# A change to a kernel

A Trainium2 kernel in raw Bass. Each change is traced through the code before it is run; then its result is given, and at the end why.

## The inputs

From the reference program:

~~~python
kernel_name = 'mk_gps_d2_gnn_r8_ed2c9f'
~~~

The reference program's inputs, by name, type and shape:

~~~text
x: float32 [1250, 512]
src: int32 [40000]
dst: int32 [40000]
L0_gnn_gamma: float32 [3, 512]
L0_gnn_beta: float32 [3, 512]
L0_gnn_W: float32 [3, 512, 512]
L0_gnn_b: float32 [3, 512]
L0_mix_Wqkv: float32 [512, 1536]
L0_mix_Wout: float32 [512, 512]
L0_mix_bout: float32 [512]
L0_ffn_gate_w: float32 [16, 512]
L0_ffn_re_w1: float32 [16, 512, 256]
L0_ffn_re_b1: float32 [16, 256]
L0_ffn_re_w2: float32 [16, 256, 512]
L0_ffn_re_b2: float32 [16, 512]
L0_ffn_se_w1: float32 [2, 512, 256]
L0_ffn_se_b1: float32 [2, 256]
L0_ffn_se_w2: float32 [2, 256, 512]
L0_ffn_se_b2: float32 [2, 512]
L1_gnn_W1: float32 [512, 1024]
L1_gnn_a_src1: float32 [4, 256]
L1_gnn_a_dst1: float32 [4, 256]
L1_gnn_b1: float32 [1024]
L1_gnn_W2: float32 [1024, 1024]
L1_gnn_a_src2: float32 [4, 256]
L1_gnn_a_dst2: float32 [4, 256]
L1_gnn_b2: float32 [1024]
L1_gnn_Wfc: float32 [1024, 512]
L1_gnn_bfc: float32 [512]
L1_mix_Wqkv: float32 [1536, 512]
L1_mix_temperature: float32 [8, 1, 1]
L1_mix_Wproj: float32 [512, 512]
L1_mix_bproj: float32 [512]
L1_ffn_gate_w: float32 [512, 16]
L1_ffn_gate_b: float32 [16]
L1_ffn_shared_w1: float32 [512, 768]
L1_ffn_shared_b1: float32 [768]
L1_ffn_shared_w2: float32 [384, 512]
L1_ffn_shared_b2: float32 [512]
L1_ffn_shared_act: float32 [5]
L1_ffn_expert_w1: float32 [16, 512, 768]
L1_ffn_expert_b1: float32 [16, 768]
L1_ffn_expert_w2: float32 [16, 384, 512]
L1_ffn_expert_b2: float32 [16, 512]
L1_ffn_expert_act: float32 [16, 5]
~~~

## The kernel

This version passes the check below. Parts that the changes do not touch are left out, as marked.

~~~python
from contextlib import ExitStack
import concourse.bass as bass
import numpy as np
from concourse import mybir
from concourse.alu_op_type import AluOpType as ALU
ACT = mybir.ActivationFunctionType
AX_X = mybir.AxisListType.X
F32 = mybir.dt.float32
F16 = mybir.dt.float16
BF16 = mybir.dt.bfloat16
I32 = mybir.dt.int32
U16 = mybir.dt.uint16
P = 128
NODES = 1250
TS = 125
NT = NODES // TS
D = 512
KT = D // P
CHUNKS = [(0, 500), (500, 500), (1000, 250)]
# ... lines 20 to 23 left out
GROUP = 4
# ... lines 25 to 32 stand in the diff
    return (top * NODES + NE * (slots - 1)) // slots
HEADS = 4
HC = 256
class Arena:
    def __init__(self, whole, start, end):
        self.whole, self.at, self.end = whole, start, end
    def take(self, words, parts=P):
        a = self.at
        self.at += words
        assert self.at <= self.end, (self.at, self.end)
        return self.whole[0:parts, a:a + words]
# ... lines 44 to 48 left out
    def sem(name):
        taken.append(nc.alloc_semaphore(name=f"{name}_{stage}"))
        return taken[-1]
# ... lines 52 to 59 left out
def bcast_mid(ap, n):
    return ap.unsqueeze(1).to_broadcast([ap.shape[0], n, ap.shape[1]])
def bcast_last(ap, n):
    return ap.unsqueeze(2).to_broadcast([ap.shape[0], ap.shape[1], n])
def stage_setup(nc, st, x):
    with ExitStack() as ctx:
        sem = stage_semaphores(nc, ctx)
        x_loaded, zeroed = sem("x_loaded"), sem("zeroed")
        block = ctx.enter_context(nc.Block())
        @block.sync
        def _(sp):
            sp.dma_start(st.res3, x.rearrange("(t p) d -> p t d", p=TS)).then_inc(x_loaded, 16)
            sp.wait_ge(x_loaded, 16)
# ... lines 73 to 88 stand in the diff
        def _(dve):
# ... lines 90 to 96 left out
def stage_layernorm(nc, st, ar, kept=None):
    stats = ar.take(NT * 6, TS).rearrange("p (t s) -> p t s", s=6)
    moments = ar.take(NT * 2, TS).rearrange("p (t s) -> p t s", s=2)
    std, rstd, shift = (ar.take(NT, TS) for _ in range(3))
    NB = 3 if kept is None else NT
    normed = ar.take(3 * D, TS).rearrange("p (b d) -> p b d", b=3) if kept is None else kept
    with ExitStack() as ctx:
        sem = stage_semaphores(nc, ctx)
# ... lines 105 to 109 left out
        def _(dve):
# ... lines 111 to 116 left out
            dve.reciprocal(rstd, std).then_inc(rstd_ready, 1)
# ... lines 118 to 121 left out
            dve.wait_ge(rstd_ready, 2)
# ... lines 123 to 129 stand in the diff
            for t in range(NT):
# ... lines 131 to 145 left out
def stage_mix(nc, st, ar, wqkv, wout, bout, temperature=None):
# ... lines 147 to 166 left out
        sem = stage_semaphores(nc, ctx)
        w_loaded, wo_loaded, b_loaded, t_loaded, raw_loaded = (
            sem("w_loaded"), sem("wo_loaded"), sem("b_loaded"), sem("t_loaded"),
            [sem(f"raw_loaded{b}") for b in range(RAWS)])
# ... lines 171 to 392 left out
    rows = ar.take(2 * NODES, TS).rearrange("p (b n) -> p b n", b=2)
# ... lines 394 to 397 left out
        sem = stage_semaphores(nc, ctx)
        edges_loaded, nodes_ready, ends_ready = sem("edges_loaded"), sem("nodes_ready"), sem("ends_ready")
        edges_turned, least_ready, step, bound_ready = (
            sem("edges_turned"), sem("least_ready"), sem("step"), sem("bound_ready"))
        iota_ready, zeros_ready, hot_ready, hot_free = (
            sem("iota_ready"), sem("zeros_ready"), sem("hot_ready"), sem("hot_free"))
        rows_summed, rows_copied, rows_turned, counts_placed = (
            sem("rows_summed"), sem("rows_copied"), sem("rows_turned"), sem("counts_placed"))
# ... lines 406 to 570 left out
def stage_graph(nc, st, ar, gamma, beta, weights, bias):
# ... lines 572 to 586 left out
    X = st.turned
    fc = [(f, c) for f in range(KT) for c in range(3)]
    with ExitStack() as ctx:
        sem = stage_semaphores(nc, ctx)
        w_loaded, w_used, par_loaded = sem("w_loaded"), sem("w_used"), sem("par_loaded")
        step, deg_ready, root_ready, diag_ready, row_spread, row_ready = (
            sem("step"), sem("deg_ready"), sem("root_ready"), sem("diag_ready"), sem("row_spread"), sem("row_ready"))
# ... lines 594 to 597 left out
        final_turned, added, par_turned, own_set, own_free = (
            sem("final_turned"), sem("added"), sem("par_turned"), sem("own_set"), sem("own_free"))
# ... lines 600 to 743 left out
    top, shared, shared_weight, swiglu = 4, 2, 0.5, False
    slots, early = P, 3
    ff, blocks, w1_cols = 256, 2, 256
    gate_w, gate_b = "L0_ffn_gate_w", None
    w1, b1, w2, b2 = "L0_ffn_re_w1", "L0_ffn_re_b1", "L0_ffn_re_w2", "L0_ffn_re_b2"
    sw1, sb1, sw2, sb2 = "L0_ffn_se_w1", "L0_ffn_se_b1", "L0_ffn_se_w2", "L0_ffn_se_b2"
class L1_EXPERTS:
    top, shared, shared_weight, swiglu = 2, 1, 1.0, True
    slots, early = P, 1
    ff, blocks, w1_cols = 384, 3, 768
    gate_w, gate_b = "L1_ffn_gate_w", "L1_ffn_gate_b"
    w1, b1, w2, b2 = "L1_ffn_expert_w1", "L1_ffn_expert_b1", "L1_ffn_expert_w2", "L1_ffn_expert_b2"
    sw1, sb1, sw2, sb2 = "L1_ffn_shared_w1", "L1_ffn_shared_b1", "L1_ffn_shared_w2", "L1_ffn_shared_b2"
    act, sact = "L1_ffn_expert_act", "L1_ffn_shared_act"
def load_expert(sp, rt, kind, ins, e):
    if e:
        sp.wait_ge(rt.w1_loaded, 32 * e)
    w1, w2, b1 = rt.slot_parts(rt.ring[:, RING_EXPERTS - 1 - e % RING_EXPERTS, :])
# ... lines 762 to 766 left out
def stage_experts(nc, st, ar, kind, ins, kept, out=None):
    total = NE + kind.shared
    rt = State()
    rt.most_pairs = most_pairs(kind)
    W, F = kind.w1_cols, kind.blocks
    SLOT = KT * W + F * D + W
    rt.ring = ar.whole[:, ar.end - RING_EXPERTS * SLOT:ar.end].rearrange("p (r n) -> p r n", r=RING_EXPERTS)
    rt.slot_parts = lambda slot: (slot[:, 0:KT * W].rearrange("p (k n) -> p k n", k=KT),
                                  slot[:, KT * W:KT * W + F * D].rearrange("p (f n) -> p f n", f=F),
# ... lines 776 to 798 stand in the diff
    combine, bias1, act5, clamps = rt.combine, rt.bias1, rt.act5, rt.clamps
    w1, w2 = rt.shared_w1, rt.shared_w2
    comb = combine.rearrange("p (t e) -> p t e", t=NT)
    gw_rows = ar.take(D, NE)
    gw = ar.take(KT * NE).rearrange("p (k e) -> p k e", k=KT)
# ... lines 804 to 814 stand in the diff
    SLOTS, MAX_PAIRS = kind.slots, rt.most_pairs
    LEVELS = -(-NODES // SLOTS)
    levels = ar.take(LEVELS, TS)
    over = ar.take(NE * LEVELS, TS).rearrange("p (e m) -> p e m", e=NE)
    steps, ends_a, ends_b, base = (ar.take(NE, TS) for _ in range(4))
    step_no, ended = ar.take(2 * MAX_PAIRS, TS), ar.take(2 * MAX_PAIRS * NE, TS)
# ... lines 821 to 824 left out
    slot_f = ar.take(kind.top * NT, TS).rearrange("p (k t) -> p k t", k=kind.top)
# ... lines 826 to 833 stand in the diff
    NU = len(units)
    if SW:
# ... lines 836 to 839 left out
        b1g = bias1.rearrange("p (m x) -> p m x", m=2)
    else:
# ... lines 842 to 847 stand in the diff
        gw_loaded, gb_loaded, b_loaded, act_loaded, gw_turned, gw_placed = (
            sem("gw_loaded"), sem("gb_loaded"), sem("b_loaded"), sem("act_loaded"), sem("gw_turned"), sem("gw_placed"))
        logits_made, logits_placed, logits_ready = sem("logits_made"), sem("logits_placed"), sem("logits_ready")
# ... lines 851 to 860 stand in the diff
        block = ctx.enter_context(nc.Block())
        @block.sync
        def _(sp):
            if kind.gate_b:
                sp.dma_start(gw, ins[kind.gate_w].rearrange("(k p) e -> p k e", p=P)).then_inc(gw_loaded, 16)
                sp.dma_start(gb, ins[kind.gate_b].unsqueeze(0).to_broadcast([TS, NE])).then_inc(gb_loaded, 16)
                sp.dma_start(act5[:, 0:NE * 5].rearrange("p (o x) -> p o x", o=1),
                             ins[kind.act].rearrange("e a -> (e a)").unsqueeze(0).unsqueeze(0)
                             .to_broadcast([P, 1, NE * 5])).then_inc(act_loaded, 16)
                sp.dma_start(act5[:, NE * 5:],
# ... lines 871 to 879 stand in the diff
                sp.dma_start(w1[n], s1[n].rearrange("(k p) n -> p k n", p=P)).then_inc(w1_loaded[n], 16)
            for n in range(kind.shared):
                sp.dma_start(w2[n], s2[n].rearrange("(k p) n -> p k n", p=P)).then_inc(w2_loaded, 16)
# ... lines 883 to 890 stand in the diff
        @block.gpsimd
        def _(pool):
            pool.memset(comb[:, :, NE:total], kind.shared_weight).then_inc(shared_set, 1)
# ... lines 894 to 910 stand in the diff
# ... lines 911 to 921 left out
            for t in range(NT):
                pe.wait_ge(logits_placed, t // 4 + 1)
# ... lines 924 to 930 stand in the diff
                    last = pe.transpose(st.bank[4][:, m * NB:(m + 1) * NB], halves[:, m, :], st.ident[0:NB, 0:NB])
# ... lines 932 to 953 left out
            for t in range(NT):
                c, at = t // 4, (t % 4) * TS
                last = pe.transpose(st.bank[1 + c][0:total, at:at + TS], comb[:, t, :], st.ident[0:TS, 0:TS])
            last.then_inc(comb_turned, 1)
            pe.wait_ge(w2_loaded, 16 * (kind.shared + 2))
# ... lines 959 to 965 stand in the diff
                bank = st.bank[DOWN[t % len(DOWN)]]
                for n in range(kind.shared):
# ... lines 968 to 973 left out
        def _(act):
# ... lines 975 to 993 left out
            for m, (n, c, f) in enumerate(units):
                c0, cn = CHUNKS[c]
                act.wait_ge(up_ready, m + 1)
                if SW:
                    if m == 0:
# ... lines 999 to 1005 stand in the diff
                                   bias=b1g[:, 1, col:col + 1]).then_inc(up_taken, 1)
# ... lines 1007 to 1013 stand in the diff
                    act.nop().then_inc(up_taken, 1)
                    if m == COUNT_AFTER:
                        act.wait_ge(soft, 5)
                        act.activation(logits, logits, ACT.Exp).then_inc(exp_ready, 1)
# ... lines 1018 to 1024 left out
        def find_places(dve):
            done = [0]
            def link(ins):
                done[0] += 1
# ... lines 1029 to 1035 stand in the diff
            for t in range(NT):
                link(dve.tensor_tensor(run[:, t + 1, :], run[:, t, :], per_tile[:, t, :], ALU.add))
# ... lines 1038 to 1045 left out
            link(dve.tensor_scalar(base, base, float(SLOTS), None, ALU.mult))
            link(dve.tensor_tensor(place_f, within, run[:, 0:NT, :], ALU.add))
# ... lines 1048 to 1059 stand in the diff
            link(dve.tensor_copy(rt.expert_of, expert_f))
# ... lines 1061 to 1079 left out
        def _(dve):
# ... lines 1081 to 1105 left out
            dve.tensor_tensor(probs, logits, bcast_last(top1, NE), ALU.subtract).then_inc(step, 1)
            dve.wait_ge(exp_ready, 1)
            dve.tensor_reduce(total_p, probs, AX_X, ALU.add).then_inc(step, 1)
            dve.wait_ge(step, 3)
            dve.reciprocal(total_p, total_p).then_inc(step, 1)
# ... lines 1111 to 1145 stand in the diff
            if SW:
                dve.wait_ge(clamp_step, 5)
# ... lines 1148 to 1156 left out
                def mix(m):
# ... lines 1158 to 1165 left out
                    dve.scalar_tensor_tensor(out=hid[n][:, f, c0:c0 + cn], in0=U, scalar=own[:, 2:3], in1=S,
                                             op0=ALU.add, op1=ALU.mult).then_inc(hid_ready, 1)
                for m in range(NU):
                    clip(m)
# ... lines 1170 to 1176 stand in the diff
                                         op0=ALU.mult, op1=ALU.add).then_inc(down_added, 1)
def stage_attention(nc, st, ar, ins):
    slots_w = ar.take(5 * NT * ONCOL, TS)
    st.slots = slots_w.rearrange("p (s t d) -> p s t d", s=5, t=NT)
    region = ar.take(2 * NT * (NODES // 2))
    rows = ar.take(4 * NODES)
    st.turned = rows.rearrange("p (k n) -> p k n", k=KT)
    spare = ar.take(2 * NODES)
    st.brow = ar.take(HEADS * HC, TS)
    diag = ar.take(8 * TS, TS).rearrange("p (b n) -> p b n", b=2)
    small = [ar.take(NT * HEADS, TS).rearrange("p (t h) -> p t h", t=NT) for _ in range(6)]
    st.top_own, st.top_all, st.top_col, st.top_diag = (
        ar.take(HEADS, TS), ar.take(HEADS, TS), ar.take(1, HEADS), ar.take(HEADS, HEADS))
# ... lines 1190 to 1196 left out
    at = 8 * HEADS * HC
# ... lines 1198 to 1211 left out
        sem = stage_semaphores(nc, ctx)
# ... lines 1213 to 1230 left out
            def turn(t):
                if t >= 2:
                    pe.wait_ge(tile_placed, 2 * (t - 1))
                for k in range(8):
                    last = turn_tile(pe, st, t, k, st.bank[4 + 2 * (t % 2) + k // 4], (k % 4) * TS)
                    if k % 4 == 3:
                        last.then_inc(tile_turned, 1)
# ... lines 1238 to 1300 left out
        sem = stage_semaphores(nc, ctx)
# ... lines 1302 to 1440 left out
        sem = stage_semaphores(nc, ctx)
        w_loaded, b_loaded, res_biased = sem("w_loaded"), sem("b_loaded"), sem("res_biased")
# ... lines 1443 to 1455 left out
            def turn(t):
                if t >= 2:
                    pe.wait_ge(tile_placed, 2 * (t - 1))
                for k in range(8):
                    last = turn_tile(pe, st, t, k, st.bank[4 + 2 * (t % 2) + k // 4], (k % 4) * TS)
                    if k % 4 == 3:
                        last.then_inc(tile_turned, 1)
# ... lines 1463 to 1491 left out
def stage_routed(nc, st, ar, kind, ins, rt, out):
    F, W, SW = kind.blocks, kind.w1_cols, kind.swiglu
    R = RING_EXPERTS
# ... lines 1495 to 1512 stand in the diff
        clamps = rt.clamps.rearrange("p (m x) -> p m x", m=2)
        gate, up, sig = ([ar.take(F * P) for _ in range(2)] for _ in range(3))
    UP = [[0, 1], [2, 3]] if SW else [[0], [2]]
# ... lines 1516 to 1530 stand in the diff
            return eng.value_load(rt.pairs[0:1, 0:1], min_val=1, max_val=rt.most_pairs - 1)
# ... lines 1532 to 1535 left out
        sums = rt.sums
        @block.sync
        def _(sp):
# ... lines 1539 to 1544 left out
            sp.wait_ge(all_added, 1)
            if out is None:
                sp.dma_start(st.res3, sums[1:NODES + 1, :].rearrange("(t p) d -> p t d", p=TS)).then_inc(sums_read, 16)
            else:
                sp.dma_start(out, sums[1:NODES + 1, :]).then_inc(sums_read, 16)
# ... lines 1550 to 1582 stand in the diff
                for b in (1, 0):
                    tile(i, i * 2 + (2 - b), b)
# ... lines 1585 to 1590 stand in the diff
            def turn(g, b, loads):
                pe.wait_ge(rows_loaded[b], loads)
                pe.wait_ge(xt_placed, g + 1)
                for k in range(KT):
                    last = pe.transpose(st.bank[XT][:, k * P:(k + 1) * P], rows[b][:, k * P:(k + 1) * P], st.ident)
                last.then_inc(rows_turned, 1)
# ... lines 1597 to 1627 left out
            more = more_pairs(pe)
# ... lines 1629 to 1639 left out
            turn_hidden(g, 1)
# ... lines 1641 to 1648 stand in the diff
            def squash(g, b):
# ... lines 1650 to 1652 left out
                else:
# ... lines 1654 to 1671 stand in the diff
                for b in (1, 0):
                    g = i * 2 + (2 - b)
# ... lines 1674 to 1703 stand in the diff
                    dve.wait_ge(up_ready, g * PARTS + (h + 1))
# ... lines 1705 to 1707 left out
                own.then_inc(up_biased, 1)
            def swiglu(g, b):
# ... lines 1710 to 1722 left out
                dve.scalar_tensor_tensor(out=hid[b], in0=up[b], scalar=own_act[b][:, 2:3], in1=sig[b],
# ... lines 1724 to 1730 stand in the diff
            if SW:
                swiglu(0, 0)
            more = more_pairs(dve)
            with dve.Fori(0, more) as i:
                for b in (1, 0):
                    g = i * 2 + (2 - b)
                    bias(g, b)
# ... lines 1738 to 1748 stand in the diff
        whole = ctx.enter_context(nc.sbuf_tensor("arena", [P, words], F32))
        st = State()
        st.bank = [ctx.enter_context(nc.psum_tensor(f"bank{i}", [P, 512], F32)) for i in range(8)]
        st.bank = [b[:, :] for b in st.bank]
        held = Arena(whole, 0, DYN)
        st.res3 = held.take(NT * D, TS).rearrange("p (t d) -> p t d", d=D)
# ... lines 1755 to 1771 stand in the diff
        st.counts_words = ar.take(NT * NODES, TS)
        st.counts = st.counts_words.rearrange("p (t n) -> p t n", t=NT)
        st.turned = ar.take(KT * NODES).rearrange("p (k n) -> p k n", k=KT)
# ... lines 1775 to 1779 left out
        st.in_deg, st.out_deg = own.take(NT, TS), own.take(NT, TS)
        stage_adjacency(nc, st, Arena(whole, own.at, words), ins["src"], ins["dst"])
        stage_graph(nc, st, Arena(whole, own.at, words), ins["L0_gnn_gamma"], ins["L0_gnn_beta"],
# ... lines 1783 to 1789 stand in the diff
        own.take(5 * NT * ONCOL + 2 * NT * (NODES // 2))
        st.turned = own.take(KT * NODES).rearrange("p (k n) -> p k n", k=KT)
        free = SplitArena(whole, [(DYN, own.at - KT * NODES), (own.at, words)])
        stage_layernorm(nc, st, Arena(whole, own.at, words))
        stage_mix(nc, st, free, ins["L1_mix_Wqkv"], ins["L1_mix_Wproj"],
                  ins["L1_mix_bproj"], ins["L1_mix_temperature"])
# ... lines 1796 to 1802 stand in the diff
    def __init__(self, whole, ranges):
        self.parts = [Arena(whole, a, b) for a, b in ranges]
    def take(self, words, parts=P):
        for a in self.parts:
            if a.at + words <= a.end:
                return a.take(words, parts)
        raise AssertionError("no room")
# ... lines 1810 to 1822 left out
~~~

## The check

Each version is built for the chip and then run in the instruction-level simulator with its race detector on. The run must end, and the outputs must be finite and agree with the reference within bounds. A version can fail by a data race, a semaphore race, a deadlock, NaN or inf, wrong values, a read of memory that it has not written, or a refusal by the build. The simulator fills memory that was never written with NaN and refuses most reads of bytes that still belong to an earlier tile.

## Change 1, to the kernel above

~~~diff
--- before.py
+++ after.py
@@ -25,8 +25,9 @@
 EPS = 1e-5
 ONCOL = 257
 NE = 16
-ROW = 532
+ROW = D + NE
 RING_EXPERTS = 3
+AHEAD = 4
 def most_pairs(kind):
     return (routed_steps(kind.top, kind.slots) + 1) // 2
 def routed_steps(top, slots):
@@ -73,16 +74,12 @@
         @block.gpsimd
         def _(pool):
             pool.memset(st.ident, 0.0).then_inc(zeroed, 1)
-            pool.memset(st.tri, 0.0).then_inc(zeroed, 1)
             pool.memset(st.before, 0.0).then_inc(zeroed, 1)
-            pool.wait_ge(zeroed, 3)
+            pool.wait_ge(zeroed, 2)
             pool.affine_select(out=st.before, in_=st.before, compare_op=ALU.is_ge, fill=1.0,
                                base=0, pattern=[[-1, TS]], channel_multiplier=1)
             pool.affine_select(out=st.ident, in_=st.ident, compare_op=ALU.not_equal, fill=1.0,
                                base=0, pattern=[[-1, P]], channel_multiplier=1)
-            tri = st.tri.rearrange("p (e j) -> p e j", j=16)
-            pool.affine_select(out=tri, in_=tri, compare_op=ALU.is_ge, fill=1.0,
-                               base=0, pattern=[[-1, 16], [1, 16]], channel_multiplier=0)
             pool.iota(st.iota16, pattern=[[1, NODES]], base=0, channel_multiplier=0,
                       allow_small_or_imprecise_dtypes=True)
         @block.vector
@@ -123,7 +120,7 @@
             for t in range(NT):
                 if t >= NB:
                     dve.wait_ge(turned_ready, t - 2)
-                dve.tensor_scalar(normed[:, t % NB, 0:D], st.res3[:, t, :], rstd[:, t:t + 1],
+                dve.tensor_scalar(normed[:, t % NB, :], st.res3[:, t, :], rstd[:, t:t + 1],
                                   shift[:, t:t + 1], ALU.mult, ALU.add).then_inc(normed_ready, 1)
         @block.tensor
         def _(pe):
@@ -776,23 +773,25 @@
                                   slot[:, KT * W + F * D:SLOT])
     rt.w1_loaded, rt.w2_loaded, rt.sums_set = (
         nc.alloc_semaphore(name=f"{what}_{kind.top}") for what in ("w1_loaded", "w2_loaded", "sums_set"))
-    rt.routed, rt.sums = st.routed[0 if out is None else 1], st.sums
+    rt.table, rt.sums = st.table, st.sums
     rt.combine = ar.take(NT * total, TS)
-    rt.bias1 = ar.take(total * kind.w1_cols // P)
+    rt.bias1 = ar.take(kind.shared * kind.w1_cols // P)
     rt.act5 = ar.take(total * 5) if kind.swiglu else None
     rt.clamps = ar.take(total * 4) if kind.swiglu else None
-    rt.place = ar.take(kind.top * NT, TS).bitcast(I32).rearrange("p (k t) -> p k t", k=kind.top)
+    rt.row_of = ar.take((2 * rt.most_pairs + AHEAD) * 2).bitcast(I32).rearrange("p (g w) -> p g w", w=2)
+    rt.first_rows = ar.take(2).bitcast(I32)
+    rt.gather_rows = [ar.take(ROW) for _ in range(2)]
+    rt.rows_loaded = [nc.alloc_semaphore(name=f"rows_loaded{b}_{kind.top}") for b in range(2)]
     rt.expert_of, rt.ring_of = (ar.take(2 * rt.most_pairs, TS).bitcast(I32) for _ in range(2))
     rt.done_by = ar.take(NE, TS).bitcast(I32)
     rt.landed_by = [ar.take(2 * rt.most_pairs, TS).bitcast(I32) for _ in range(2)]
     rt.pairs = ar.take(1, TS).bitcast(I32)
-    rt.scattered = nc.alloc_semaphore(name=f"scattered_{kind.top}")
     rt.rows = kept
     own = ar if out is None else Arena(ar.whole, *st.counts16_at)
     rt.shared_w1 = [own.take(KT * kind.w1_cols).rearrange("p (k n) -> p k n", k=KT) for _ in range(kind.shared)]
     rt.shared_w2 = [own.take(kind.blocks * D).rearrange("p (f n) -> p f n", f=kind.blocks) for _ in range(kind.shared)]
     stage_front(nc, st, Arena(ar.whole, ar.at, ar.end - kind.early * SLOT), kind, ins, rt)
-    stage_routed(nc, st, SplitArena(ar.whole, [(DYN, DYN + KT * NODES + NT * ROW), (ar.at, ar.end - RING_EXPERTS * SLOT)]),
+    stage_routed(nc, st, SplitArena(ar.whole, [(DYN, DYN + KT * NODES + NT * D), (ar.at, ar.end - RING_EXPERTS * SLOT)]),
                  kind, ins, rt, out)
 def stage_front(nc, st, ar, kind, ins, rt):
     total, F, SW = NE + kind.shared, kind.blocks, kind.swiglu
@@ -804,11 +803,22 @@
     gb = ar.take(NE, TS)
     logits, probs, picked = (ar.take(NT * NE, TS).rearrange("p (t e) -> p t e", t=NT) for _ in range(3))
     top1, total_p = ar.take(NT, TS), ar.take(NT, TS)
-    above, equal = (ar.take(NT * NE * NE, TS).rearrange("p (t e j) -> p t e j", t=NT, e=NE) for _ in range(2))
     comb_t = ar.take(NODES, total)
     logits_t = comb_t[0:NE, :]
     grid = lambda: ar.take(NT * NE, TS).rearrange("p (t e) -> p t e", t=NT)
-    rank, place_f, pick = grid(), grid(), grid()
+    left, place_f, pick, desc = grid(), grid(), grid(), grid()
+    chosen = [grid() for _ in range(kind.top)]
+    best, best_desc = ar.take(NT, TS), ar.take(NT, TS)
+    TILES = 2 * rt.most_pairs
+    lanes = ar.take(P, TS)
+    token = ar.take(2 * NT, TS).rearrange("p (w t) -> p w t", w=2)
+    tile_f, lane_f = (ar.take(kind.top * NT, TS).rearrange("p (k t) -> p k t", k=kind.top) for _ in range(2))
+    is_lane = ar.take(kind.top * NT * P // 2, TS).bitcast(BF16).rearrange("p (k t n) -> p k t n", k=kind.top, t=NT)
+    is_tile = ar.take(NT * TILES, TS).rearrange("p (t n) -> p t n", t=NT)
+    of_tile = ar.take(kind.top * NT * TILES, TS).bitcast(BF16).rearrange("p (k t w n) -> p k t w n", k=kind.top, t=NT, w=2)
+    from_row, to_row, no_token = ar.take(TILES), ar.take(TILES), ar.take(TILES)
+    spare_row = ar.take(1)
+    first_rows = rt.first_rows
     mask_flat = ar.take(NT * NE, TS)
     mask = mask_flat.rearrange("p (t e) -> p t e", t=NT)
     run = ar.take((NT + 1) * NE, TS).rearrange("p (t e) -> p t e", t=NT + 1)
@@ -826,8 +836,8 @@
     b2 = ar.take(D, total)
     brow_w = 2 * P if SW else P
     per = kind.w1_cols // brow_w
-    b1_rows = ar.take(brow_w, total * per)
-    NB = total * per
+    NB = kind.shared * per
+    b1_rows = ar.take(brow_w, NB)
     exps = ar.take(total * 2).rearrange("p (e m) -> p e m", m=2) if SW else None
     hid = [ar.take(F * NODES).rearrange("p (f n) -> p f n", f=F) for _ in range(kind.shared)]
     units = [(n, c, f) for n in range(kind.shared) for c in range(len(CHUNKS)) for f in range(F)]
@@ -842,6 +852,7 @@
         UP = [(1,), (2,), (3,)]
     COUNT_AFTER = 2 if SW else 4
     DOWN = [4, 5, 6, 7]
+    ROWS_AT = 3
     TAKES = len(UP[0])
     with ExitStack() as ctx:
         sem = stage_semaphores(nc, ctx)
@@ -851,10 +862,12 @@
         b1_turned, b1_placed, step, exp_ready, comb_ready = (
             sem("b1_turned"), sem("b1_placed"), sem("step"), sem("exp_ready"), sem("comb_ready"))
         shared_set, comb_turned, comb_placed = sem("shared_set"), sem("comb_turned"), sem("comb_placed")
-        soft, clamp_step, chain = sem("soft"), sem("clamp_step"), sem("chain")
+        soft, clamp_step, chain, ranked = sem("soft"), sem("clamp_step"), sem("chain"), sem("ranked")
         w1_loaded, w2_loaded = [sem(f"w1_loaded{n}") for n in range(kind.shared)], sem("w2_loaded")
-        counted, counts_used, iotas_ready, mask_ready, slots_known = (
-            sem("counted"), sem("counts_used"), sem("iotas_ready"), sem("mask_ready"), sem("slots_known"))
+        counted, counts_used, iotas_ready, mask_ready = (
+            sem("counted"), sem("counts_used"), sem("iotas_ready"), sem("mask_ready"))
+        table_set, marks_ready, rows_found, rows_known, first_copied, knowing = (
+            sem("table_set"), sem("marks_ready"), sem("rows_found"), sem("rows_known"), sem("first_copied"), sem("knowing"))
         up_ready, up_taken, hid_ready = sem("up_ready"), sem("up_taken"), sem("hid_ready")
         gate_ready, up_clipped, sig_ready, mixed = sem("gate_ready"), sem("up_clipped"), sem("sig_ready"), sem("mixed")
         down_ready, down_added = sem("down_ready"), sem("down_added")
@@ -871,9 +884,8 @@
                              ins[kind.sact].unsqueeze(0).to_broadcast([P, 5])).then_inc(act_loaded, 16)
             else:
                 sp.dma_start(gw_rows, ins[kind.gate_w]).then_inc(gw_loaded, 16)
-            sp.dma_start(b1_rows[0:NE * per, :], ins[kind.b1].rearrange("e (f n) -> (e f) n", n=brow_w)).then_inc(b_loaded, 16)
             sb1 = ins[kind.sb1].rearrange("(f n) -> f n", n=brow_w) if SW else ins[kind.sb1].rearrange("e (f n) -> (e f) n", n=brow_w)
-            sp.dma_start(b1_rows[NE * per:NB, :], sb1).then_inc(b_loaded, 16)
+            sp.dma_start(b1_rows, sb1).then_inc(b_loaded, 16)
             s1 = [ins[kind.sw1]] if SW else [ins[kind.sw1][n] for n in range(kind.shared)]
             s2 = [ins[kind.sw2]] if SW else [ins[kind.sw2][n] for n in range(kind.shared)]
             for n in range(kind.shared):
@@ -883,8 +895,12 @@
             sp.dma_start(b2[0:NE, :], ins[kind.b2]).then_inc(w2_loaded, 16)
             sb2 = ins[kind.sb2].unsqueeze(0) if SW else ins[kind.sb2]
             sp.dma_start(b2[NE:total, :], sb2).then_inc(w2_loaded, 16)
+            sp.dma_start(rt.table[1:NODES + 1, 0:D].rearrange("(t p) d -> p t d", p=TS), rt.rows).then_inc(table_set, 16)
             for e in range(kind.early):
                 load_expert(sp, rt, kind, ins, e)
+            sp.wait_ge(comb_ready, 1)
+            sp.dma_start(rt.table[1:NODES + 1, D:ROW].rearrange("(t p) e -> p t e", p=TS),
+                         comb[:, :, 0:NE]).then_inc(table_set, 16)
             for t in range(NT):
                 sp.wait_ge(down_added, t + 1)
                 sp.dma_start(rt.sums[1 + t * TS:1 + (t + 1) * TS, :], st.res3[:, t, :]).then_inc(rt.sums_set, 16)
@@ -894,17 +910,26 @@
             for out, by in ((levels, SLOTS), (step_no, 1), (even, 2)):
                 pool.iota(out, pattern=[[by, out.shape[1]]], base=0, channel_multiplier=0,
                           allow_small_or_imprecise_dtypes=True).then_inc(iotas_ready, 1)
-            pool.iota(rt.rows[:, :, D], pattern=[[TS, NT]], base=1, channel_multiplier=1,
+            pool.iota(lanes, pattern=[[1, P]], base=0, channel_multiplier=0,
                       allow_small_or_imprecise_dtypes=True).then_inc(iotas_ready, 1)
-            pool.wait_ge(iotas_ready, 4)
-            pool.wait_ge(slots_known, 1)
-            pool.wait_ge(st.routed_zeroed, 16 * len(st.made_rows))
-            for k in range(kind.top):
-                for t in range(NT):
-                    pool.indirect_dma_start(
-                        out=rt.routed, out_offset=bass.IndirectOffsetOnAxis(
-                            ap=rt.place[:, k, t:t + 1].bitcast(mybir.dt.uint32), axis=0),
-                        in_=rt.rows[:, t, :], in_offset=None).then_inc(rt.scattered, 16)
+            pool.iota(desc, pattern=[[0, NT], [-1, NE]], base=NE, channel_multiplier=0,
+                      allow_small_or_imprecise_dtypes=True).then_inc(iotas_ready, 1)
+            pool.iota(token[:, 0, :], pattern=[[1, NT]], base=1, channel_multiplier=0,
+                      allow_small_or_imprecise_dtypes=True).then_inc(iotas_ready, 1)
+            pool.iota(token[:, 1, :], pattern=[[0, NT]], base=0, channel_multiplier=1,
+                      allow_small_or_imprecise_dtypes=True).then_inc(iotas_ready, 1)
+            pool.iota(spare_row, pattern=[[0, 1]], base=NODES + 1, channel_multiplier=1,
+                      allow_small_or_imprecise_dtypes=True).then_inc(iotas_ready, 1)
+            pool.wait_ge(rows_known, 1)
+            pool.wait_ge(table_set, 32)
+            for b in range(2):
+                pool.tensor_copy(first_rows[:, b:b + 1], rt.row_of[:, b, 1:2]).then_inc(first_copied, 1)
+            pool.wait_ge(first_copied, 2)
+            for b in range(2):
+                pool.indirect_dma_start(
+                    out=rt.gather_rows[b], out_offset=None, in_=rt.table,
+                    in_offset=bass.IndirectOffsetOnAxis(ap=first_rows[:, b:b + 1].bitcast(mybir.dt.uint32), axis=0)
+                    ).then_inc(rt.rows_loaded[b], 16)
         @block.tensor
         def _(pe):
             pe.wait_ge(gw_loaded, 16)
@@ -924,7 +949,7 @@
                 last = pe.transpose(st.bank[0][0:TS, t * NE:(t + 1) * NE], logits_t[:, t * TS:(t + 1) * TS],
                                     st.ident[0:NE, 0:NE])
             last.then_inc(logits_ready, 1)
-            pe.wait_ge(b_loaded, 32)
+            pe.wait_ge(b_loaded, 16)
             if SW:
                 halves = b1_rows.rearrange("p (n m) -> p m n", m=2)
                 for m in range(2):
@@ -959,7 +984,17 @@
             pe.wait_ge(counts_used, 1)
             pe.wait_ge(b1_placed, 1)
             pe.wait_ge(comb_placed, 3)
-            for t in range(NT):
+            def find_rows():
+                pe.wait_ge(marks_ready, 1)
+                for k in range(kind.top):
+                    for t in range(NT):
+                        last = pe.matmul(st.bank[0][:, 0:2 * TILES], is_lane[:, k, t, :],
+                                         of_tile[:, k, t].rearrange("p w n -> p (w n)"),
+                                         start=(k == 0 and t == 0), stop=(k == kind.top - 1 and t == NT - 1))
+                last.then_inc(rows_found, 1)
+            for t in range(NT):
+                if t == ROWS_AT:
+                    find_rows()
                 pe.wait_ge(hid_ready, NU - F * (2 - t // 4))
                 if t >= len(DOWN):
                     pe.wait_ge(down_added, t - len(DOWN) + 1)
@@ -999,7 +1034,7 @@
                         act.wait_ge(act_loaded, 32)
                     if m >= RING:
                         act.wait_ge(hid_ready, m - RING + 1)
-                    col = NE * F + f
+                    col = f
                     act.activation(gate[:, m % RING, 0:cn], st.bank[UP[m % 2][0]][:, 0:cn], ACT.Identity,
                                    bias=b1g[:, 0, col:col + 1]).then_inc(up_taken, 1)
                     act.activation(up[:, m % RING, 0:cn], st.bank[UP[m % 2][1]][:, 0:cn], ACT.Identity,
@@ -1007,7 +1042,7 @@
                     if m >= RING - 1:
                         sigmoid(m - RING + 1)
                 else:
-                    col = (NE + n) * F + f
+                    col = n * F + f
                     act.activation(hid[n][:, f, c0:c0 + cn], st.bank[UP[m % 3][0]][:, 0:cn], ACT.Gelu,
                                    bias=bias1[:, col:col + 1]).then_inc(hid_ready, 1)
                     act.wait_ge(hid_ready, m + 1)
@@ -1029,7 +1064,6 @@
                 ins.then_inc(chain, 1)
                 dve.wait_ge(chain, done[0])
             dve.wait_ge(counted, 1)
-            dve.wait_ge(iotas_ready, 4)
             per_tile = st.bank[7][0:TS, 0:NT * NE].rearrange("p (t e) -> p t e", t=NT)
             within = st.bank[6][0:TS, 0:NT * NE].rearrange("p (t e) -> p t e", t=NT)
             link(dve.memset(run[:, 0, :], 0.0))
@@ -1048,12 +1082,18 @@
             dve.nop().then_inc(counts_used, 1)
             link(dve.tensor_tensor(place_f, place_f, bcast_mid(base, NT), ALU.add))
             for k in range(kind.top):
-                link(dve.scalar_tensor_tensor(out=pick, in0=rank, scalar=float(k), in1=place_f,
-                                              op0=ALU.is_equal, op1=ALU.mult))
+                link(dve.tensor_tensor(pick, chosen[k], place_f, ALU.mult))
                 link(dve.tensor_reduce(slot_f[:, k, :], pick, AX_X, ALU.add))
-            link(dve.tensor_copy(rt.place, slot_f))
-            link(dve.tensor_copy(rt.rows[:, :, D + 1:D + 1 + NE], comb[:, :, 0:NE]))
-            dve.nop().then_inc(slots_known, 1)
+            link(dve.tensor_scalar(tile_f, slot_f, 1.0 / P, 8388608.0 - 0.5 + 0.5 / P, ALU.mult, ALU.add))
+            link(dve.tensor_scalar(tile_f, tile_f, -8388608.0, None, ALU.add))
+            link(dve.scalar_tensor_tensor(out=lane_f, in0=tile_f, scalar=-float(P), in1=slot_f,
+                                          op0=ALU.mult, op1=ALU.add))
+            for k in range(kind.top):
+                link(dve.tensor_tensor(is_lane[:, k], bcast_mid(lanes, NT), bcast_last(lane_f[:, k, :], P), ALU.is_equal))
+                link(dve.tensor_tensor(is_tile, bcast_mid(step_no, NT), bcast_last(tile_f[:, k, :], TILES), ALU.is_equal))
+                for w in range(2):
+                    link(dve.tensor_tensor(of_tile[:, k, :, w, :], is_tile, bcast_last(token[:, w, :], TILES), ALU.mult))
+            dve.nop().then_inc(marks_ready, 1)
             link(dve.tensor_tensor(ended, bcast_last(step_no, NE), bcast_mid(ends, 2 * MAX_PAIRS), ALU.is_ge))
             link(dve.tensor_reduce(expert_f, ended, AX_X, ALU.add))
             link(dve.tensor_scalar(expert_f, expert_f, float(NE - 1), None, ALU.min))
@@ -1111,35 +1151,38 @@
             dve.wait_ge(step, 4)
             dve.tensor_tensor(probs, probs, bcast_last(total_p, NE), ALU.mult).then_inc(step, 1)
             dve.wait_ge(step, 5)
-            this = probs.unsqueeze(3).to_broadcast([TS, NT, NE, NE])
-            that = probs.unsqueeze(2).to_broadcast([TS, NT, NE, NE])
-            dve.tensor_tensor(above, that, this, ALU.is_gt).then_inc(step, 1)
-            dve.tensor_tensor(equal, that, this, ALU.is_equal).then_inc(step, 1)
-            dve.wait_ge(step, 7)
-            tri = st.tri.rearrange("p (e j) -> p e j", j=NE).unsqueeze(1).to_broadcast([TS, NT, NE, NE])
-            dve.tensor_tensor(equal, equal, tri, ALU.mult).then_inc(step, 1)
-            dve.wait_ge(step, 8)
-            dve.tensor_tensor(above, above, equal, ALU.add).then_inc(step, 1)
-            dve.wait_ge(step, 9)
-            dve.tensor_reduce(rank, above, AX_X, ALU.add).then_inc(step, 1)
-            dve.wait_ge(step, 10)
-            dve.tensor_scalar(mask, rank, float(kind.top), None, ALU.is_lt).then_inc(mask_ready, 1)
-            dve.tensor_scalar(picked, rank, float(kind.top), None, ALU.is_lt).then_inc(soft, 1)
+            dve.wait_ge(iotas_ready, 8)
+            turns = [0]
+            def turn(ins):
+                turns[0] += 1
+                ins.then_inc(ranked, 1)
+                dve.wait_ge(ranked, turns[0])
+            for k in range(kind.top):
+                now = left if k else probs
+                turn(dve.tensor_reduce(best, now, AX_X, ALU.max))
+                if k == 0:
+                    turn(dve.tensor_copy(top1, best))
+                turn(dve.tensor_tensor(pick, now, bcast_last(best, NE), ALU.is_equal))
+                turn(dve.tensor_tensor(pick, pick, desc, ALU.mult))
+                turn(dve.tensor_reduce(best_desc, pick, AX_X, ALU.max))
+                turn(dve.tensor_tensor(chosen[k], pick, bcast_last(best_desc, NE), ALU.is_equal))
+                turn(dve.scalar_tensor_tensor(out=left, in0=chosen[k], scalar=-4.0, in1=now,
+                                              op0=ALU.mult, op1=ALU.add))
+            dve.tensor_scalar(mask, left, -1.0, None, ALU.is_lt).then_inc(mask_ready, 1)
+            dve.tensor_scalar(picked, left, -1.0, None, ALU.is_lt).then_inc(soft, 1)
             if SW:
                 dve.wait_ge(soft, 2)
                 dve.tensor_tensor(picked, picked, probs, ALU.mult).then_inc(soft, 1)
                 dve.wait_ge(soft, 3)
             else:
-                dve.tensor_reduce(top1, probs, AX_X, ALU.max).then_inc(soft, 1)
-                dve.wait_ge(soft, 3)
-                dve.tensor_tensor(logits, probs, bcast_last(top1, NE), ALU.subtract).then_inc(soft, 2)
+                dve.tensor_tensor(logits, probs, bcast_last(top1, NE), ALU.subtract).then_inc(soft, 3)
                 dve.wait_ge(exp_ready, 2)
                 dve.tensor_tensor(picked, picked, logits, ALU.mult).then_inc(soft, 1)
                 dve.wait_ge(soft, 6)
             dve.tensor_reduce(total_p, picked, AX_X, ALU.add).then_inc(step, 1)
-            dve.wait_ge(step, 11)
+            dve.wait_ge(step, 6)
             dve.reciprocal(total_p, total_p).then_inc(step, 1)
-            dve.wait_ge(step, 12)
+            dve.wait_ge(step, 7)
             dve.tensor_tensor(comb[:, :, 0:NE], picked, bcast_last(total_p, NE), ALU.mult).then_inc(comb_ready, 1)
             dve.wait_ge(comb_ready, 1)
             find_places(dve)
@@ -1170,7 +1213,28 @@
                     if m >= 1:
                         mix(m - 1)
                 mix(NU - 1)
-            for t in range(NT):
+            def know_rows():
+                found = st.bank[0][:, 0:2 * TILES].rearrange("p (w n) -> p w n", w=2)
+                dve.wait_ge(rows_found, 1)
+                known = [0]
+                def link(ins):
+                    known[0] += 1
+                    ins.then_inc(knowing, 1)
+                    dve.wait_ge(knowing, known[0])
+                link(dve.tensor_scalar(no_token, found[:, 0, :], 0.5, None, ALU.is_lt))
+                link(dve.tensor_scalar(from_row, found[:, 0, :], float(TS), 1.0 - TS, ALU.mult, ALU.add))
+                link(dve.tensor_tensor(from_row, from_row, found[:, 1, :], ALU.add))
+                link(dve.tensor_scalar(from_row, from_row, 0.0, None, ALU.max))
+                link(dve.scalar_tensor_tensor(out=to_row, in0=no_token, scalar=spare_row, in1=from_row,
+                                              op0=ALU.mult, op1=ALU.add))
+                link(dve.memset(rt.row_of[:, 0:AHEAD, 0:1], 0))
+                link(dve.memset(rt.row_of[:, TILES:TILES + AHEAD, 1:2], 0))
+                link(dve.tensor_copy(rt.row_of[:, AHEAD:AHEAD + TILES, 0], to_row))
+                link(dve.tensor_copy(rt.row_of[:, 0:TILES, 1], from_row))
+                dve.nop().then_inc(rows_known, 1)
+            for t in range(NT):
+                if t == ROWS_AT + 2:
+                    know_rows()
                 dve.wait_ge(down_ready, t + 1)
                 dve.scalar_tensor_tensor(out=st.res3[:, t, :], in0=st.bank[DOWN[t % len(DOWN)]][0:TS, :],
                                          scalar=kind.shared_weight, in1=st.res3[:, t, :],
@@ -1495,18 +1559,16 @@
     TILES = 2 * rt.most_pairs
     PARTS = 2 if SW else 1
     WP = W // PARTS
-    rows = [ar.take(ROW) for _ in range(2)]
+    rows, rows_loaded = rt.gather_rows, rt.rows_loaded
     xt = [ar.take(KT * P).rearrange("p (k n) -> p k n", k=KT) for _ in range(2)]
     W2_AT, B1_AT = KT * W, KT * W + F * D
     biased = [ar.take(W) for _ in range(2)]
+    first_rows = rt.first_rows
     hid = [ar.take(F * P) for _ in range(2)]
     ht = [ar.take(F * P).rearrange("p (f n) -> p f n", f=F) for _ in range(2)]
     y = [ar.take(D) for _ in range(2)]
-    spare_row = ar.take(1)
-    taken_by = ar.take(1)
-    to_row = ar.take(TILES + 2).bitcast(I32)
-    weight = ar.take(TILES + 2)
-    own_row = [ar.take(1).bitcast(I32) for _ in range(2)]
+    weight = ar.take(TILES)
+    own_row = [ar.take(2).bitcast(I32) for _ in range(2)]
     if SW:
         own_act = [ar.take(5) for _ in range(2)]
         own_clamp = [ar.take(4).rearrange("p (m a) -> p m a", m=2) for _ in range(2)]
@@ -1516,15 +1578,14 @@
     HT, XT, DOWN = 4, 5, [6, 7]
     with ExitStack() as ctx:
         sem = stage_semaphores(nc, ctx)
-        rows_loaded = [sem("rows_loaded_even"), sem("rows_loaded_odd")]
         w1_loaded, w2_loaded, sums_read = rt.w1_loaded, rt.w2_loaded, sem("sums_read")
-        rows_turned, xt_placed, row_known = sem("rows_turned"), sem("xt_placed"), sem("row_known")
-        spare_set, up_ready, up_biased, hid_ready = sem("spare_set"), sem("up_ready"), sem("up_biased"), sem("hid_ready")
+        rows_turned, xt_placed, rows_used = sem("rows_turned"), sem("xt_placed"), sem("rows_used")
+        up_ready, up_biased, hid_ready = sem("up_ready"), sem("up_biased"), sem("hid_ready")
         hid_turned, ht_placed, down_ready, y_made = (
             sem("hid_turned"), sem("ht_placed"), sem("down_ready"), sem("y_made"))
         own_set, clipped, sig_ready, mixed = sem("own_set"), sem("clipped"), sem("sig_ready"), sem("mixed")
-        row_copied, all_added = sem("row_copied"), sem("all_added")
-        loads_over, add_begun = sem("loads_over"), sem("add_begun")
+        row_copied, all_added, first_copied = sem("row_copied"), sem("all_added"), sem("first_copied")
+        add_begun, gather_begun = sem("add_begun"), sem("gather_begun")
         landed = [nc.alloc_semaphore(name=f"landed{b}_{kind.top}") for b in range(2)]
         block = ctx.enter_context(nc.Block())
         def more_pairs(eng):
@@ -1550,33 +1611,49 @@
             sp.wait_ge(sums_read, 16)
         @block.gpsimd
         def _(pool):
-            pool.iota(spare_row, pattern=[[0, 1]], base=NODES + 1, channel_multiplier=1,
-                      allow_small_or_imprecise_dtypes=True).then_inc(spare_set, 1)
-            pool.wait_ge(rt.sums_set, 16 * NT)
-            def know_row(g, b, column):
-                pool.wait_ge(row_known, g + 1)
-                pool.tensor_copy(own_row[b], column).then_inc(row_copied, 1)
+            def know_row(b, pair):
+                pool.tensor_copy(own_row[b], pair).then_inc(row_copied, 1)
+            def gather(g, b):
+                pool.wait_ge(rows_used, g + 3)
+                pool.wait_ge(row_copied, g + 2)
+                pool.nop().then_inc(gather_begun, 1)
+                pool.indirect_dma_start(
+                    out=rows[b], out_offset=None, in_=rt.table,
+                    in_offset=bass.IndirectOffsetOnAxis(ap=own_row[b][:, 1:2].bitcast(mybir.dt.uint32), axis=0)
+                    ).then_inc(rows_loaded[b], 16)
             def add_rows(g, b):
                 pool.wait_ge(y_made, g + 3)
-                pool.wait_ge(row_copied, g + 2)
                 pool.nop().then_inc(add_begun, 1)
                 pool.indirect_dma_start(
-                    out=sums, out_offset=bass.IndirectOffsetOnAxis(ap=own_row[b].bitcast(mybir.dt.uint32), axis=0),
+                    out=sums, out_offset=bass.IndirectOffsetOnAxis(ap=own_row[b][:, 0:1].bitcast(mybir.dt.uint32), axis=0),
                     in_=y[b], in_offset=None, compute_op=ALU.add).then_inc(landed[b], 16)
             def tile(i, g, b):
                 earlier = [pool.value_load(rt.landed_by[odd][0:1, bass.ds(g, 1)], min_val=16, max_val=16 * TILES)
                            for odd in range(2)]
+                pool.wait_ge(rows_loaded[b], i * 16 + (48 - 16 * b))
                 pool.wait_ge(landed[b], i * 16 + (16 - 16 * b))
-                know_row(g, b, to_row[:, bass.ds(g, 1)])
+                know_row(b, rt.row_of[:, bass.ds(g + AHEAD, 1), :].rearrange("p a w -> p (a w)"))
+                gather(g, b)
                 for odd in range(2):
                     pool.wait_ge(landed[odd], earlier[odd])
                 add_rows(g, b)
             pool.nop().then_inc(row_copied, 1)
-            know_row(0, 0, to_row[:, 0:1])
-            add_rows(0, 0)
-            know_row(1, 1, to_row[:, 1:2])
-            pool.wait_ge(landed[0], 16)
-            add_rows(1, 1)
+            for b in range(2):
+                pool.wait_ge(rows_loaded[b], 16)
+                pool.tensor_copy(first_rows[:, b:b + 1], rt.row_of[:, 2 + b, 1:2]).then_inc(first_copied, 1)
+                pool.wait_ge(first_copied, b + 1)
+                pool.wait_ge(rows_used, b + 1)
+                pool.indirect_dma_start(
+                    out=rows[b], out_offset=None, in_=rt.table,
+                    in_offset=bass.IndirectOffsetOnAxis(ap=first_rows[:, b:b + 1].bitcast(mybir.dt.uint32), axis=0)
+                    ).then_inc(rows_loaded[b], 16)
+            pool.wait_ge(rt.sums_set, 16 * NT)
+            for g in range(2):
+                know_row(g, rt.row_of[:, g + AHEAD, :])
+                gather(g, g)
+                if g:
+                    pool.wait_ge(landed[0], 16)
+                add_rows(g, g)
             tile(0, 2, 0)
             more = more_pairs(pool)
             with pool.Fori(1, more) as i:
@@ -1585,6 +1662,7 @@
             tile(more, more * 2 + 1, 1)
             for b in range(2):
                 pool.wait_ge(landed[b], more * 16 + 16)
+                pool.wait_ge(rows_loaded[b], more * 16 + 48)
             pool.nop().then_inc(all_added, 1)
         @block.tensor
         def _(pe):
@@ -1641,8 +1719,6 @@
             bring_down(g, 1)
         @block.scalar
         def _(act):
-            def load(g, b):
-                act.dma_start(rows[b], rt.routed[bass.ds(g * P, P), :]).then_inc(rows_loaded[b], 16)
             def place_hidden(g, b):
                 act.wait_ge(hid_turned, g + 1)
                 act.copy(ht[b].rearrange("p f n -> p (f n)"), st.bank[HT][:, 0:F * P]).then_inc(ht_placed, 1)
@@ -1654,18 +1730,12 @@
                     act.wait_ge(up_biased, g + 3)
                     act.activation(hid[b], biased[b], ACT.Gelu).then_inc(hid_ready, 1)
             def weigh(g, b):
-                act.wait_ge(row_known, g + 1)
+                act.wait_ge(rows_used, g + 1)
                 act.wait_ge(row_copied, g + 2)
                 act.wait_ge(down_ready, g + 2)
                 act.activation(y[b], st.bank[DOWN[b]], ACT.Copy, scale=weight[:, bass.ds(g, 1)]).then_inc(y_made, 1)
-            act.wait_ge(rt.scattered, 16 * kind.top * NT)
-            load(0, 0)
-            load(1, 1)
             act.nop().then_inc(ht_placed, 1)
             act.nop().then_inc(y_made, 2)
-            for b in range(2):
-                act.wait_ge(row_known, b + 1)
-                load(2 + b, b)
             squash(0, 0)
             more = more_pairs(act)
             with act.Fori(0, more) as i:
@@ -1674,30 +1744,19 @@
                     place_hidden(g - 1, 1 - b)
                     squash(g, b)
                     weigh(g - 1, 1 - b)
-                    act.wait_ge(row_known, g + 2)
-                    load(g + 3, 1 - b)
             g = more * 2 + 1
             place_hidden(g - 1, 0)
             squash(g, 1)
             weigh(g - 1, 0)
             place_hidden(g, 1)
             weigh(g, 1)
-            for b in range(2):
-                act.wait_ge(rows_loaded[b], more * 16 + 32)
-                act.nop().then_inc(loads_over, 1)
         @block.vector
         def _(dve):
             def place(g, b):
                 e = expert_of(dve, g)
                 dve.wait_ge(rows_turned, g + 1)
                 dve.tensor_copy(xt[b].rearrange("p k n -> p (k n)"), st.bank[XT]).then_inc(xt_placed, 1)
-                token = rows[b][:, D:D + 1]
-                if not (isinstance(g, int) and g == 0):
-                    dve.wait_ge(row_known, g)
-                dve.tensor_scalar(taken_by, token, 0.0, spare_row, ALU.is_equal, ALU.mult).then_inc(own_set, 1)
-                dve.tensor_copy(weight[:, bass.ds(g, 1)], rows[b][:, bass.ds(e + (D + 1), 1)])
-                dve.wait_ge(own_set, g + 1)
-                dve.tensor_tensor(to_row[:, bass.ds(g, 1)], taken_by, token, ALU.add).then_inc(row_known, 1)
+                dve.tensor_copy(weight[:, bass.ds(g, 1)], rows[b][:, bass.ds(e + D, 1)]).then_inc(rows_used, 1)
             def bias(g, b):
                 r = ring_of(dve, g)
                 for h in range(PARTS):
@@ -1724,7 +1783,6 @@
                                          op0=ALU.add, op1=ALU.mult).then_inc(hid_ready, 1)
             dve.nop().then_inc(xt_placed, 1)
             dve.nop().then_inc(up_biased, 2)
-            dve.wait_ge(spare_set, 1)
             place(0, 0)
             place(1, 1)
             bias(0, 0)
@@ -1738,11 +1796,12 @@
                     place(g + 1, 1 - b)
                     if SW:
                         swiglu(g, b)
+            dve.nop().then_inc(rows_used, 2)
             g = more * 2 + 1
             bias(g, 1)
             if SW:
                 swiglu(g, 1)
-DYN = 12790
+DYN = 12534
 def build(nc, ins, out):
     with ExitStack() as ctx:
         words = 53200
@@ -1755,17 +1814,16 @@
         st.ident = held.take(P)
         st.ones = held.take(P)
         st.blockmask = held.take(P)
-        st.tri = held.take(256, TS)
         st.eps, st.eps6 = held.take(1), held.take(1)
         st.inv = held.take(2, TS)
         st.iota16 = held.take(NODES // 2, EC).bitcast(F16)
         st.counts16_at = (held.at, held.at + NT * NODES // 2)
         st.counts16 = held.take(NT * NODES // 2, TS).bitcast(U16).rearrange("p (t n) -> p t n", t=NT)
         st.before = held.take(TS, TS)
-        st.routed = [nc.dram_tensor(f"routed_rows{n}", (P * (most_pairs(kind) * 2 + 2), ROW), F32, kind="Internal").ap()
-                     for n, kind in enumerate((L0_EXPERTS, L1_EXPERTS))]
-        st.sums = nc.dram_tensor("token_sums", (P * (-(-(NODES + 1 + P) // P)), D), F32, kind="Internal").ap()
-        st.made_rows = [(made, ROW) for made in st.routed] + [(st.sums, D)]
+        TABLE = P * (-(-(NODES + 1 + P) // P))
+        st.table = nc.dram_tensor("token_rows", (TABLE, ROW), F32, kind="Internal").ap()
+        st.sums = nc.dram_tensor("token_sums", (TABLE, D), F32, kind="Internal").ap()
+        st.made_rows = [(st.table, ROW), (st.sums, D)]
         st.routed_zeroed = nc.alloc_semaphore(name="routed_zeroed")
         stage_setup(nc, st, ins["x"])
         ar = Arena(whole, DYN, words)
@@ -1783,7 +1841,7 @@
                     ins["L0_gnn_W"], ins["L0_gnn_b"])
         ar = Arena(whole, DYN, words)
         st.turned = ar.take(KT * NODES).rearrange("p (k n) -> p k n", k=KT)
-        kept = ar.take(NT * ROW, TS).rearrange("p (t d) -> p t d", t=NT)
+        kept = ar.take(NT * D, TS).rearrange("p (t d) -> p t d", t=NT)
         stage_layernorm(nc, st, Arena(whole, ar.at, words), kept)
         stage_experts(nc, st, Arena(whole, ar.at, words), L0_EXPERTS, ins, kept)
         own = Arena(whole, DYN, words)
@@ -1796,7 +1854,7 @@
         stage_attention(nc, st, Arena(whole, DYN, words), ins)
         ar = Arena(whole, DYN, words)
         st.turned = ar.take(KT * NODES).rearrange("p (k n) -> p k n", k=KT)
-        kept = ar.take(NT * ROW, TS).rearrange("p (t d) -> p t d", t=NT)
+        kept = ar.take(NT * D, TS).rearrange("p (t d) -> p t d", t=NT)
         stage_layernorm(nc, st, Arena(whole, ar.at, words), kept)
         stage_experts(nc, st, Arena(whole, ar.at, words), L1_EXPERTS, ins, kept, out)
 class SplitArena:
~~~

### Trace

1. The hunks in order:
   - Constants: `ROW` becomes 512 + 16 = 528, `AHEAD = 4`.
   - Setup: `st.tri` and its memset go, `zeroed` wait 3 → 2.
   - Layernorm: `normed` is written at full width D.
   - `stage_experts`: `rt.table`, `row_of`, `first_rows`, `gather_rows`, `rows_loaded` replace `place` and `scattered`.
   - Front buffers: `left`, `chosen`, `is_lane`, `of_tile`, the row vectors; the bias shrinks to the shared experts.
   - Front sp and pool: two table writes, eight iotas, two gathers.
   - Front pe: `find_rows` on bank 0. Front act: bias columns.
   - Front dve: iterative top-k, slot to tile and lane, `know_rows`.
   - Routed stage: loads become gathers on pool, with `rows_used`.
   - Build: `DYN` 12534, one table.

2. `DYN` falls by 256, the words of `st.tri`. `zeroed` has two memsets left and a wait of 2. `kept` is now NT * D words, and the split range uses `NT * D` too. These agree.

3. Does the iota wait count right? `levels`, `step_no`, `even` give 3, `lanes` 4, `desc` 5, the two `token` rows 7, `spare_row` 8; dve waits for 8 before ranking. Pool blocks on nothing before these. Closed.

4. Top-k. `best` is the row maximum, `pick` marks equality, times `desc` = 16 - e, and the largest mark wins, so a tie goes to the lowest index. `left` = now - 4 * chosen, at most -3 for a chosen entry; `mask` tests below -1. Each operation of the loop over `kind.top` is followed by a wait on `ranked`.
   The `soft` total: the passing SW branch waits 2 after `picked`, so one increment lies in left-out lines. Without SW, 1 + 1 + 3 = 5 meets `act.wait_ge(soft, 5)`, and the product makes 6. `step` goes 5, 6, 7. Closed.

5. Table writes. The pool wait on `routed_zeroed` is removed. Is the zeroing ordered before the table write on sp and the read of row 0? The lines that zero `made_rows` are left out. The old sp writes to `rt.sums`, zeroed in the same list, had no printed wait of their own either. The deciding lines are unseen, so no fault can be shown here.
   `TABLE` = 128 * 11 = 1408; the largest spare row is 1251 + 127 = 1378. In bounds.

6. `find_rows`. For top 4, `routed_steps` = (5000 + 2032) // 128 = 54, 27 pairs, TILES 54, so 108 fp32 columns fit bank 0. The stationary operand is [125, 128] bf16 and the moving one [125, 108] bf16; tokens up to 10 and partitions up to 124 are exact. One accumulation group, `start` only on the first matmul, matches the Trainium skill's PSUM page on `first_mm`.
   Bank 0 may also carry an up unit in the SW stage; that list is left out. The comb transposes into banks 1 to 3 and `comb_placed` precede the group, so printed lines give no conflict.

7. Waiting cycle between front engines? PE reaches `find_rows` at t = 3 and needs `marks_ready`, which dve gives before its down loop. DVE reaches `know_rows` at t = 5, after down products 0 to 4; PE's t = 4 needs only `down_added` 1. No cycle.

8. The slot arithmetic. `tile_f` = slot * (1/128) + (8388608 - 0.5 + 0.5/128), then minus 8388608. The intent is rounding to an integer at 2^23. Is every sum in the range where fp32 spacing is 1? The constant is 8388607.50390625, below 2^23, where spacing is 0.5. The Trainium skill's VectorE pages state fp32 computation and an fp32 immediate, so the constant becomes 8388607.5.
   - Slot 0: 0 + 8388607.5 is representable, and the subtraction leaves -0.5.
   - Slot 31: 8388607.5 + 0.2421875 rounds down to 8388607.5, again -0.5.
   - Slot 33: 8388607.7578125 rounds to 8388608, giving 0.
   - Slot 127: 8388608.492 rounds to 8388608, giving 0.
   - Slot 128: 8388608.5 is a tie and goes to even 8388608, giving 0 instead of 1.
   - Slot 256: 8388609.5 ties to 8388610, giving 2, right.

   Would wider intermediate arithmetic save slot 0? The first operation stores into the F32 `tile_f`, and 8388607.5039 still rounds to 8388607.5 there. The first tile therefore stays wrong either way.

9. What reads it? `is_tile` compares `step_no` 0, 1, 2, … with `tile_f`; -0.5 equals none, so the marks of slots 0 to 31 are all zero. For slot 128, `lane_f` = 128 - 0 = 128, while `lanes` ends at 127, so `is_lane` is all zero. These pairs never enter `found`.
   In `know_rows` the empty lane has `no_token` = 1, `from_row` = max(-124, 0) = 0 and `to_row` a spare row. The lane gathers the zero row and adds nothing to its token. Expert 0's first slots are numbered from 0, since the old loads read `g * P` from g = 0 and `base` is a multiple of SLOTS. About 32 tokens of expert 0, plus lane 0 of each filled odd tile, lose an expert's contribution, in both layers. The result stays finite.

10. Remaining handshakes. `row_copied` starts at 1, and know_row(0) makes 2, which gather(0) waits for. gather(0) needs `rows_used` 3, from place(2), which does not need add_rows(0). At the end `dve.nop().then_inc(rows_used, 2)` takes 2*more+2 to 2*more+4, what the last gather needs. `rows_loaded[b]` runs 16, 32, 48, and tile(0, 2, 0) waits 48. The last extra gathers read `row_of` up to index TILES + 3, set to 0 by the memset. The pool closes with `more * 16 + 48`: for b = 0, gathers 2 + 1 + (more) = more + 3. This agrees.

11. Weighing. The handshakes close as far as printed. The rounding constant acts on every schedule and drops routed pairs from the sums silently, with no hang and no NaN. The forecast is finite but wrong output; the remaining doubt is whether the bounds are loose enough to admit some tens of altered tokens, and the unseen zeroing order.

Verdict before the run: it gives wrong values (chance of passing: 22 in 100).

### Result

The version failed with a semaphore race.

~~~text
SemaphoreRace: DVE (I-5884) increments semaphore 239:rows_used_4570 from 48 to 50 and is not ordered after Pool (I-4980)'s wait for it >= 47, which can be met by DVE (I-5812) (incremented it to 47) and also by this update: on hardware the wait may pass after either.
~~~

## Trying a fix

Step 10 counted `dve.nop().then_inc(rows_used, 2)` but did not order it. With 48 = 2*more+2, `more` is 23: Pool's wait for 47 is `gather(44, 0)`, I-5812 is the `weight` copy of `place(46, 0)`, and I-5884 is the nop. The nop is sequencer work that does not wait for that copy to complete, and nothing orders it after Pool's wait either, so its update could stand in for the copy while `rows[b]` is still read. The nop line set it off. A repair can order the nop after the counted increments; DVE waiting for its own 2*more+2 does so and cannot close a cycle with Pool. The other printed nops on waited counts come first or follow a wait. Steps 8 and 9 show a second fault, confirmed by recounting: slot 0 gives tile -0.5, slot 128 gives 0. The half has to be added at small magnitude, then rounded at 12582912, where spacing is 1.

~~~diff
--- before.py
+++ after.py
@@ -1085,6 +1085,7 @@
                 link(dve.tensor_tensor(pick, chosen[k], place_f, ALU.mult))
                 link(dve.tensor_reduce(slot_f[:, k, :], pick, AX_X, ALU.add))
-            link(dve.tensor_scalar(tile_f, slot_f, 1.0 / P, 8388608.0 - 0.5 + 0.5 / P, ALU.mult, ALU.add))
-            link(dve.tensor_scalar(tile_f, tile_f, -8388608.0, None, ALU.add))
+            link(dve.tensor_scalar(tile_f, slot_f, 1.0 / P, 0.5 / P - 0.5, ALU.mult, ALU.add))
+            link(dve.tensor_scalar(tile_f, tile_f, 12582912.0, None, ALU.add))
+            link(dve.tensor_scalar(tile_f, tile_f, -12582912.0, None, ALU.add))
             link(dve.scalar_tensor_tensor(out=lane_f, in0=tile_f, scalar=-float(P), in1=slot_f,
                                           op0=ALU.mult, op1=ALU.add))
@@ -1797,4 +1798,5 @@
                     if SW:
                         swiglu(g, b)
+            dve.wait_ge(rows_used, more * 2 + 2)
             dve.nop().then_inc(rows_used, 2)
             g = more * 2 + 1
~~~

DVE reaches 2*more+2 through its own `place` calls, so the new wait ends and the nop follows every increment that the waits for 47 and 48 count. Slot 128q+r becomes q+(r-63.5)/128, never a tie, and rounds to q for slots 0 and 128 too. `link` counts the extra operation itself, and no buffer grows. The remaining risk is a fault in the second expert layer or in left-out lines that this race hid. Chance of passing: 77 in 100.

The patched version passed the check.

The run confirms that the patched version passes, though it was not run on a chip. The added wait cures the race; it gives up the freedom of `bias(g, 1)` to start before the last `weight` copy has completed. "Steps 8 and 9 show a second fault, confirmed by recounting" goes too far: the recount covers the arithmetic, but no run failed by it. The rounding hunk was not tested alone, so neither its need nor its effect is proven.

## Why change 1 failed

The Trainium skill's PSUM page states the deciding rule: a nop belongs to the sequencer, which waits only for dispatch of earlier engine instructions, so its increment is no completion signal. Before the change `row_known` paced the reloads of `rows[b]`, and in the printed lines only the `tensor_tensor` into `to_row` raised it, never a nop.

On a chip the rule allows harm: a gather could overwrite `rows[b]` while its weight copy still reads. For place(46) later DVE work makes this unlikely; place(47), nearest the nop, is the more exposed. Whether the window is ever hit was not run.

The trace in hindsight. Step 10 went wrong. It said that `dve.nop().then_inc(rows_used, 2)` "takes 2*more+2 to 2*more+4". The sum is right, but it assumed that the nop lands after every copy. The neighbours show otherwise: `place` increments on a `tensor_copy`, no `wait_ge(rows_used, ...)` stands before the nop, and Pool waits on intermediate values. Step 7 checked waiting cycles only, not who can meet a wait.

Steps 8 and 9 forecast wrong values. The failing version stopped at the race, and the patched version replaces the rounding lines, so no run bears that forecast out. The -0.5 matters only if some of the slots 0 to 31 are in use, as step 9 inferred from the old loads, and whether the bounds would notice stayed open. Step 11 ranked this unproved consequence as certain on every schedule. Its "The handshakes close as far as printed" rests on step 10's assumption about the nop and is false for the same reason.

To carry over. When a nop tops up a semaphore that engine instructions on the same queue also increment, check that a wait for the full earlier count stands before it. Without it, the nop is still safe for a wait if it is ordered after that wait, or after the increments which that wait counts; test each wait on the semaphore for one of the two.
